# A change to a kernel

A Trainium2 kernel in raw Bass. Each change is traced through the code before it is run; then its result is given, and at the end why.

## The inputs

From the reference program:

~~~python
kernel_name = 'mk_audio_tower_d4_tok_audfeat512_r4_7ce488'
~~~

The reference program's inputs, by name, type and shape:

~~~text
x: float32 [4, 750, 128]
L0_tok_weight: float32 [128, 384]
L0_tok_bias: float32 [128]
L0_attn_expand: float32 [128, 544]
L0_attn_project: float32 [256, 128]
L0_attn_position_bias_mult: float32 []
L0_ffn_gfc1_w: float32 [128, 128]
L0_ffn_gfc1_b: float32 [128]
L0_ffn_gfc2_w: float32 [8, 128]
L0_ffn_gfc2_b: float32 [8]
L0_ffn_W1: float32 [512, 128]
L0_ffn_b1: float32 [512]
L0_ffn_W2: float32 [128, 512]
L0_ffn_b2: float32 [128]
L0_ffn_ln_g: float32 [128]
L0_ffn_ln_b: float32 [128]
L0_ffn_tv_W1: float32 [8, 512, 128]
L0_ffn_tv_b1: float32 [8, 512]
L0_ffn_tv_W2: float32 [8, 128, 512]
L0_ffn_tv_b2: float32 [8, 128]
L0_ffn_tv_ln_g: float32 [8, 128]
L0_ffn_tv_ln_b: float32 [8, 128]
L1_attn_Wq: float32 [128, 128]
L1_attn_bq: float32 [128]
L1_attn_Wk: float32 [128, 128]
L1_attn_bk: float32 [128]
L1_attn_Wv: float32 [128, 128]
L1_attn_bv: float32 [128]
L1_attn_Wo: float32 [128, 128]
L1_attn_bo: float32 [128]
L1_ffn_gate_Wk: float32 [128, 128]
L1_ffn_gate_bk: float32 [128]
L1_ffn_expert_queries: float32 [8, 128]
L1_ffn_Wqkv: float32 [8, 384, 128]
L1_ffn_bqkv: float32 [8, 384]
L1_ffn_Wo: float32 [8, 128, 128]
L1_ffn_bo: float32 [8, 128]
L1_ffn_g1: float32 [8, 128]
L1_ffn_be1: float32 [8, 128]
L1_ffn_W1: float32 [8, 512, 128]
L1_ffn_bf1: float32 [8, 512]
L1_ffn_W2: float32 [8, 128, 512]
L1_ffn_bf2: float32 [8, 128]
L1_ffn_g2: float32 [8, 128]
L1_ffn_be2: float32 [8, 128]
L2_attn_Wq: float32 [128, 128]
L2_attn_Wk: float32 [128, 128]
L2_attn_Wv: float32 [128, 128]
L2_attn_W1: float32 [16, 256]
L2_attn_b1: float32 [16]
L2_attn_W2: float32 [1, 16]
L2_attn_b2: float32 [1]
L2_ffn_attn_w: float32 [128, 1]
L2_ffn_attn_b: float32 [1]
L2_ffn_gate_w: float32 [128, 8]
L2_ffn_gate_b: float32 [8]
L2_ffn_w1: float32 [8, 128, 512]
L2_ffn_b1: float32 [8, 512]
L2_ffn_w2: float32 [8, 512, 128]
L2_ffn_b2: float32 [8, 128]
L3_attn_Wq: float32 [1024, 128]
L3_attn_Wk: float32 [1024, 128]
L3_attn_Wv: float32 [1024, 128]
L3_attn_Wo: float32 [128, 1024]
L3_ffn_gate_w: float32 [128, 8]
L3_ffn_gate_b: float32 [8]
L3_ffn_w1: float32 [8, 128, 256]
L3_ffn_b1: float32 [8, 256]
L3_ffn_w2: float32 [8, 256, 128]
L3_ffn_b2: float32 [8, 128]
~~~

## The kernel

This version passes the check below. Parts that the changes do not touch are left out, as marked.

~~~python
from contextlib import ExitStack, contextmanager
from dataclasses import dataclass
import concourse.bass as bass
from concourse import mybir
F32 = mybir.dt.float32
BF16 = mybir.dt.bfloat16
ALU = mybir.AluOpType
ACT = mybir.ActivationFunctionType
X = mybir.AxisListType.X
XY = mybir.AxisListType.XY
B, T_IN, D = 4, 750, 128
CONTEXT = 3
T = T_IN - CONTEXT + 1
P = 128
NT = (T + P - 1) // P
TP = NT * P
H0 = 3 * P
HALVES = ((0, H0), (H0, T))
E = 8
QK0 = 16
HD = D // E
F = 512
FT = F // P
F3 = 256
WINDOW = 128
PAD = WINDOW // 2
TPAD = TP + 2 * PAD
EPS = 1e-5
MERGE = 0.03
FAR = -1.0e30
W1_Q, W1_K, W1_V, W1_O, W1_BIAS, W1_END = 0, 128, 256, 384, 1536, 1545
WQ_BIAS, WQ_END = 384, 386
WR_O, WR_UP, WR_DOWN, WR_BIAS, WR_NORM, WR_END = 0, 128, 640, 1154, 1159, 1161
# ... lines 34 to 37 left out
CONST = [
# ... lines 39 to 45 left out
    ("q2", P), ("k2", P), ("v2", P), ("hq2", P), ("hk2", P), ("b1_2", 1), ("w2_2", 1),
    ("pool_w", 1), ("gate_w2", 8), ("gate_w3", 8),
]
ROWS = [
    ("tok_b", P), ("mult", 1), ("gfc2_b", 8), ("b2", P), ("tv_b2", E * P), ("ln_g", P),
    ("ln_b", P), ("bv1", P), ("bo1", P), ("b2_2", 1), ("pool_b", 1), ("gate_b2", 8), ("gate_b3", 8),
]
def offsets(parts):
    at, out = 0, {}
    for name, width in parts:
        out[name] = (at, width)
        at += width
    return out, at
# ... lines 59 to 65 stand in the diff
    "feat_ready", "feat_done",
    "tok_ready", "tok_done_v", "tok_done_a",
    "turned0", "turned1", "copied0", "copied1",
    "var_ready", "rstd_ready",
    "scores_ready", "max_ready", "probs_ready", "heads_ready",
# ... lines 71 to 76 left out
    "group_ready", "lifted", "fold_ready", "fold_done",
# ... lines 78 to 86 left out
class Tally:
# ... lines 88 to 96 left out
    def take(self, name, count=1):
        self.n[name] = self.n.get(name, 0) + count
        return self.now(name)
    @contextmanager
    def loop(self, eng, name, turns, entered):
        before = dict(self.n)
        eng.sem_inc(entered, 1)
# ... lines 104 to 111 left out
LANES = 2
def in_turns(first, second):
    for _ in first:
        next(second)
    assert next(second, None) is None
@dataclass
class Lane:
# ... lines 119 to 137 left out
    def xT_(self):
# ... lines 139 to 147 left out
LAYER0 = Attention(NT, lambda u: causal_keys(u % NT), 0.25, "rel")
# ... lines 149 to 153 left out
PLACE = 32
GROUP = P // PLACE
UNITS = 2 * E * NT
HALF = GROUP * NT
BLOCKS = UNITS // SIDE
LEAD = 6
# ... lines 160 to 176 left out
def expert_steps(e):
# ... lines 178 to 188 left out
    now, before, after, keys = e < RUN, e > 0, e + 1 < RUN, e + 2 < RUN
    peaks = [("peak", e, 1, i) for i in range(LEAD, HALF)] if now else []
    if after:
        peaks += [("peak", e + 1, 0, i) for i in range(HALF)] + [("peak", e + 1, 1, i) for i in range(LEAD)]
    peaks = iter(peaks)
# ... lines 194 to 263 left out
TANH_SLOTS = 3
# ... lines 265 to 287 left out
def last_attention_cost(i):
    tiles = [last_entry(i - lag)[2] for lag in (0, SPREAD_LAG, WEIGH_LAG)]
    fill, spread, weigh = (0 if u is None else u + 1 for u in tiles)
# ... lines 291 to 368 left out
def audio_tower(nc, A, per_turn):
    with ExitStack() as ctx:
        def sb(name, shape, dt=F32):
            return ctx.enter_context(nc.sbuf_tensor(name, shape, dt))
        S = {name: ctx.enter_context(nc.semaphore(name)) for name in SEMAPHORES}
        ps = ctx.enter_context(nc.psum_tensor("ps", [P, 8, 512], F32))
        const = sb("const", [P, CONST_END])
        rows = sb("rows", [P, ROWS_END])
# ... lines 377 to 382 left out
        xT = sb("xT", [P, TP + CONTEXT - 1])
# ... lines 384 to 388 left out
        xnT = sb("xnT", [P, TPAD])
        attT = sb("attT", [P, TP])
        QT = sb("QT", [P, 2, TP])
        KT = sb("KT", [P, 2, TP])
        V = sb("V", [P, NT + 1, D])
        hid = sb("hid", [P, FT, TP])
        masked = sb("masked", [P, 2, TP])
        probs = sb("probs", [P, 2, TP])
        probsT = sb("probsT", [P, 6, P])
        merged = sb("merged", [P, 2 * F])
# ... lines 399 to 411 left out
        spread = sb("spread", [P, P])
# ... lines 413 to 417 left out
        maskb = sb("maskb", [P, 3 * P], BF16)
        identb = sb("identb", [P, P], BF16)
        V32_0 = sb("V32", [P, NT, E, PLACE])
        peaks = sb("peaks", [P, 2, NT, GROUP])
        peaks2 = sb("peaks2", [P, 2, NT, SHIFT, GROUP], BF16)
        rsum = sb("rsum", [P, 2, 3 * GROUP])
        add_w = sb("add_w", [P, 64])
        hqb = sb("hqb", [P, TP // 8])
        lng = sb("lng", [P, P])
        lnb = sb("lnb", [P, P])
        pool_w = sb("pool_w", [P, P])
# ... lines 429 to 441 left out
        keyT = q_room[:, 0:TPAD]
        X_END = TP + CONTEXT - 1
        M_END = X_END + 2 * F
# ... lines 445 to 447 left out
        lanes = (Lane(0, xT=xT[:, :], h=h, xn=xn, x1=x1, y=y, xnT=xnT[:, :], merged=merged[:, :],
                      merged_b2=merged_b2[:, :], spread=spread[:, :], **of_lane[0]),
                 Lane(1, xT=parts_room[:, 0:X_END], h=tokens(q_room[:, TPAD:TPAD + TP]),
                      xn=tokens(q_room[:, TPAD + TP:TPAD + 2 * TP]), x1=tokens(k_room[:, 0:TP]),
                      y=tokens(k_room[:, TP:2 * TP]), xnT=k_room[:, 2 * TP:2 * TP + TPAD],
                      merged=parts_room[:, X_END:M_END], merged_b2=parts_room[:, M_END:M_END + P],
                      spread=parts_room[:, M_END + P:M_END + 2 * P], **of_lane[1]))
# ... lines 455 to 475 left out
        def C(name):
            at, width = CONST_AT[name]
            return const[:, at:at + width]
        def R(name):
            at, width = ROWS_AT[name]
            return rows[:, at:at + width]
        ident, ones = C("ident"), C("ones")
        xT_ = xnT[:, PAD:PAD + TP]
        onerow = const[0:1, CONST_AT["ones"][0]:CONST_AT["ones"][0] + P]
        def row(ap):
            return ap[0:1]
        def tile_of(ap, t):
            return ap[:, t * P:(t + 1) * P]
        def flat(ap):
            return ap[:, :, :].rearrange("p t d -> p (t d)")
# ... lines 491 to 517 left out
        tails = (
            TailLane(0, h=h, hn=tokens(piece(q_room, 0)), xn=xn, xT=xT_, QT=(QT[:, 0, :], QT[:, 1, :]),
                     V=(V[:, 0:NT, :], x1[:, :, :]), probs=(probs[:, 0, :], probs[:, 1, :]), probsT=probsT[:, :, :],
                     **lane_small(0)),
            TailLane(1, h=tokens(piece(k_room, 0)), hn=tokens(piece(k_room, 1)), xn=tokens(piece(k_room, 2)),
                     xT=piece(k_room, 3), QT=(piece(q_room, 1), piece(q_room, 2)),
                     V=(tokens(piece(q_room, 3)), y[:, :, :]), probs=(piece(parts_room, 0), piece(parts_room, 1)),
# ... lines 525 to 537 left out
        more_probsT = tokens(shared[:, SPARE:SPARE + TP])
        more_probs = shared[:, SPARE + TP:SPARE + 2 * TP]
        def last_probs(lane, i):
            return (*lane.probs, more_probs)[LAST_UNIT[i] % 3]
# ... lines 542 to 545 left out
        def mask_ap(spec, u):
            n = spec.keys(u)
            at = CONST_AT[spec.mask][0] + (NT - 1 - u % NT) * P
            return cut(const[:, at:at + n], n)
        block = ctx.enter_context(nc.Block())
# ... lines 551 to 561 stand in the diff
            def load_wq(x):
                x %= E
                sp.dma_start(wq[:, 0:WQ_BIAS], A["l1"][x, :, 0:W1_O]).then_inc(S["wq_loaded"], 16)
                sp.dma_start(wq[:, WQ_BIAS:WQ_END], A["l1"][x, :, W1_BIAS:W1_BIAS + 2]).then_inc(S["wq_loaded"], 16)
            def load_wr(x):
                x %= E
                sp.dma_start(wr[:, :], A["l1"][x, :, W1_O:W1_END]).then_inc(S["wr_loaded"], 16)
                sp.dma_start(bv[:, :], A["l1_rows"][x, 0:P].rearrange("(p o) -> p o", o=1)).then_inc(S["wr_loaded"], 16)
                sp.dma_start(wrow[:, P:6 * P], A["l1_rows"][x, P:6 * P].partition_broadcast(P))\
                    .then_inc(S["wr_loaded"], 16)
            def load_x(b):
                lane = lanes[b % LANES]
                sp.wait_ge(S["x_free"], n.take("x_free"))
                sp.dma_start(lane.xT[:, 0:T_IN], A["xT"][b, :, :]).then_inc(S[f"x_loaded{lane.k}"], 16)
            def spill(first):
                for b in range(first, first + LANES):
                    sp.wait_ge(S["h_ready"], n.take("h_ready"))
                    sp.dma_start(saved["h"][b, :, :], flat(lanes[b % LANES].h)).then_inc(S["h_spilled"], 16)
                    if b + LANES < B:
                        load_x(b + LANES)
                for b in range(first, first + LANES):
                    sp.wait_ge(S["front_done"], n.take("front_done"))
                    sp.dma_start(saved["xn"][b, :, :], flat(lanes[b % LANES].xn)).then_inc(S["front_spilled"], 16)
                    sp.dma_start(saved["xT"][b, :, :], lanes[b % LANES].xT_).then_inc(S["front_spilled"], 16)
                sp.wait_ge(S["h_spilled"], n.take("h_spilled", 16 * LANES))
                sp.wait_ge(S["front_spilled"], n.take("front_spilled", 32 * LANES))
                sp.sem_inc(S["lane_free"], LANES)
            def spill_merged(b):
                sp.wait_ge(S["merged"], n.take("merged"))
                sp.dma_start(saved["h"][b, :, :], flat(h)).then_inc(S["merged_spilled"], 16)
                sp.wait_ge(S["merged_spilled"], n.take("merged_spilled", 16))
            def load_hn(b):
                sp.dma_start(flat(tails[b % 2].hn), saved["h"][b, :, :]).then_inc(S[f"hn_loaded_{b % 2}"], 16)
# ... lines 595 to 602 left out
            def experts():
                for e in range(-1, RUN + 1):
# ... lines 605 to 608 left out
                    for what, *at in expert_steps(e):
                        n.take("ring_done", ENTRIES.get(what, 0))
                        if what == "values" and at[1] == 1:
# ... lines 612 to 617 left out
                            if first_of_stage(x + 1):
                                sp.dma_start(xT_, saved["xT"][batch_of(x + 1), :, :]).then_inc(S["xt_loaded"], 16)
                            if first_of_stage(e - 1):
                                spill_merged(batch_of(e - 2))
                                sp.dma_start(flat(h), saved["h"][batch_of(e - 1), :, :]).then_inc(S["h_loaded"], 16)
# ... lines 623 to 629 left out
                        elif what == "merge" and at[1] == 0 and e < RUN:
                            sp.wait_ge(S["wr_free"], n.take("wr_free"))
                            load_wr(e)
                            if first_of_stage(e):
                                sp.wait_ge(S["base_ready"], n.now("base_ready"))
                                sp.dma_start(flat(xn), saved["xn"][batch_of(e), :, :]).then_inc(S["base_loaded"], 16)
                            if e == RUN - 1:
                                sp.wait_ge(S["ring_done"], n.now("ring_done"))
                                load_hn(0)
                                load_hn(1)
# ... lines 640 to 645 stand in the diff
            for b in range(0, B, LANES):
                spill(b)
            experts()
            spill_merged(STAGES[-1])
            sp.sem_inc(S["out_free_0"], 1)
            def store(b):
# ... lines 652 to 654 left out
                sp.dma_start(A["out"][b, 0:full, :].rearrange("(t p) d -> p t d", p=P), lane.h[:, 0:NT - 1, :])\
                    .then_inc(S["h_stored"], 16)
                sp.dma_start(A["out"][b, full:T, :], lane.h[0:T - full, NT - 1, :]).then_inc(S["h_stored"], 16)
                sp.wait_ge(S["h_stored"], n.take("h_stored", 32))
                sp.sem_inc(S[f"out_free_{k}"], 1)
            sp.wait_ge(S["shared_free"], n.take("shared_free"))
            sp.dma_start(third_w, A["l3"].rearrange("e p n -> p e n")).then_inc(S["third_loaded"], 16)
# ... lines 662 to 664 left out
            sp.dma_start(fourth_w, A["l4"].rearrange("e p n -> p e n")).then_inc(S["fourth_loaded"], 16)
# ... lines 666 to 675 left out
        def _(pool):
# ... lines 677 to 683 left out
            def over(ap):
                return ap.unsqueeze(1).to_broadcast([P, NT, D])
            def split():
                pool.wait_ge(S["rounded_ready"], n.take("rounded_ready"))
                pool.sem_inc(S["parts_ready"], 1)
# ... lines 689 to 703 left out
            def experts():
                pool.wait_ge(S["front_done"], n.take("front_done", B))
                pool.wait_ge(S["lane_free"], n.take("lane_free", LANES + B))
# ... lines 707 to 717 left out
                for e in range(-1, RUN + 1):
# ... lines 719 to 727 left out
                    for what, *at in expert_steps(e):
# ... lines 729 to 734 left out
                        elif what == "norm2" and at[1] == 4:
                            pool.wait_ge(S["y_normed"], n.take("y_normed"))
                            affine(y, R_G2, R_BE2, "y_affine")
                            pool.sem_inc(S["wr_free"], 1)
            def front(lane):
                for norms in (2, 1, 0, 0, 2, 1, 0):
                    power(norms, lane)
                    yield
# ... lines 743 to 749 left out
        def _(pe):
# ... lines 751 to 765 left out
            def feat(blocks, rhs, wait=True):
                base = n.now("feat_done")
                i = 0
                for w in blocks:
                    m = w.shape[1]
                    for lo, hi in HALVES:
                        if i >= 4:
                            pe.wait_ge(S["feat_done"], base + (i - 3))
                        pe.matmul(ps[0:m, i % 4, 0:hi - lo], w, rhs[:, lo:hi], start=True, stop=True)\
                            .then_inc(S["feat_ready"], 1)
                        i += 1
                n.take("feat_done", i)
                if wait:
                    pe.wait_ge(S["feat_done"], n.now("feat_done"))
            def tok(tiles, products, done, width=D):
                base = n.now(done)
                for t in range(tiles):
                    if t >= 4:
                        pe.wait_ge(S[done], base + (t - 3))
# ... lines 785 to 789 left out
            def attention(spec, query, key, value, dv):
                def scores(u):
                    keys = spec.keys(u)
                    width = keys if keys <= 512 else keys // 2
                    parts = range(keys // width)
                    masked_by = maskb[:, 0:2 * P] if spec.product_mask == "band" else None
                    for a in parts:
                        mm = pe.matmul(ps[:, 2 * (u % 2) + a, 0:width], query(u), key(u)[:, a * width:(a + 1) * width],
                                       start=True, stop=masked_by is None,
                                       skip_group_check=True)
                    if masked_by is not None:
                        left = min(masked_by.shape[1], keys)
                        for a in parts:
                            lo, hi = max(a * width, keys - left), (a + 1) * width
                            if lo < hi:
                                at = lo - (keys - left)
                                mm = pe.matmul(ps[:, 2 * (u % 2) + a, lo - a * width:width], identb[:, :],
                                               masked_by[:, at:at + hi - lo], start=False, stop=True,
                                               skip_group_check=True)
                    mm.then_inc(S["scores_ready"], 1)
                def spread_out(u):
                    pe.wait_ge(S["probs_ready"], n.take("probs_ready"))
                    tiles = key_tiles(spec.keys(u))
                    for half in range(2):
                        for j in tiles[3 * half:3 * half + 3]:
                            mm = pe.transpose(ps[:, 4 + half, (j % 3) * P:(j % 3 + 1) * P],
                                              probs[:, u % 2, j * P:(j + 1) * P], ident)
                        if tiles[3 * half:]:
                            mm.then_inc(S[f"turned{half}"], 1)
                def weigh(u):
                    tiles = key_tiles(spec.keys(u))
                    for j in tiles:
                        if j % 3 == 0:
                            pe.wait_ge(S[f"copied{j // 3}"], n.take(f"copied{j // 3}"))
                        mm = pe.matmul(ps[:, 6 + u % 2, 0:dv], probsT[:, j, :], value(u, j),
                                       start=(j == 0), stop=(j == len(tiles) - 1))
                    mm.then_inc(S["heads_ready"], 1)
                scores(0)
                scores(1)
                for u in range(spec.units):
                    spread_out(u)
                    if u + 2 < spec.units:
                        scores(u + 2)
                    weigh(u)
            def fuse(heads):
                base, at = n.now("fuse_done"), {}
# ... lines 836 to 851 left out
            def experts():
# ... lines 853 to 956 left out
                def keys(x, i):
# ... lines 958 to 964 left out
                    pe.matmul(out[:, 0:hi - lo], w, xT_[:, lo:hi], start=True, stop=True).then_inc(S["ring_ready"], 1)
# ... lines 966 to 997 left out
                        elif what == "keys":
                            keys(*at)
                        elif what == "values":
                            values(*at)
# ... lines 1002 to 1022 stand in the diff
                    pe.wait_ge(S[operand_ready], n.take(operand_ready))
                pe.wait_ge(S[x_loaded], n.take(x_loaded, 16))
                tw = C("tok_w")
                tok(NT, lambda t: [(onerow, row(R("tok_b")))] +
# ... lines 1027 to 1039 stand in the diff
                tok(NT, lambda t: [(tile_of(hid[:, 2, :], t), pj[:, 0:P]), (tile_of(attT, t), pj[:, P:2 * P])],
                    "tok_done_v")
                yield
                turn_x(lane)
                feat([C("gfc1")], xT_)
                yield
                operand()
                pe.matmul(ps[:, 4, 0:8], lane.spread[:, :], C("gfc2"), start=True, stop=True)\
# ... lines 1048 to 1051 left out
                pe.matmul(ps[:, 5 + lane.k, :], ident, C("w1w2")[:, 0:F], start=False, stop=True)\
# ... lines 1053 to 1055 left out
                if lane.k == 0:
                    pe.wait_ge(S["first_merged"], n.take("first_merged", LANES))
# ... lines 1058 to 1063 left out
                feat([C("rope_qa"), C("rope_qb"), C("rope_ka"), C("rope_kb")], xT_, False)
                vrow = row(C("valid"))
                tok(NT + 1, lambda t: [(vrow[:, t * P:(t + 1) * P], row(R("bv1"))), (tile_of(lane.xnT, t), C("v1"))],
                    "tok_done_a")
                pe.wait_ge(S["feat_done"], n.now("feat_done"))
                operand()
                attention(LAYER1, lambda u: tile_of(QT[:, 0, :], u), lambda u: keyT[:, u * P:(u + 2) * P],
                          lambda u, j: V[:, u + j, :], D)
                operand()
                yield
                turn_x(lane)
                feat([C("gate_k")], xT_)
# ... lines 1076 to 1082 stand in the diff
                def operand(k):
                    pe.wait_ge(S[f"operand_ready_{k}"], n.take(f"operand_ready_{k}"))
                def turn(lane, k, bank):
                    pe.wait_ge(S[f"normed_{k}"], n.take(f"normed_{k}"))
                    for half in range(2):
                        for t in range(3):
                            mm = pe.transpose(ps[:, bank + half, t * P:(t + 1) * P], lane.xn[:, 3 * half + t, :], ident)
# ... lines 1090 to 1093 left out
                def done(k, count):
                    if count > 0:
                        pe.wait_ge(S[f"feat_done_{k}"], base[k] + count)
# ... lines 1097 to 1214 left out
                def last(lane, k, i):
# ... lines 1216 to 1224 left out
                    def spread(half):
# ... lines 1226 to 1311 left out
                def bias(lane, k, i):
# ... lines 1313 to 1361 left out
        def _(act):
            n = Tally("scalar", per_turn)
            def turned(dst):
                act.wait_ge(S["turned1"], n.take("turned1"))
                act.activation(dst[:, H0:T], ps[:, 5, 0:T - H0], ACT.Copy).then_inc(S["copied1"], 1)
# ... lines 1367 to 1371 left out
            def feat(blocks, half_sum=half_sum):
                i = 0
                for func, dst, opts in blocks:
                    for half, (lo, hi) in enumerate(HALVES):
                        act.wait_ge(S["feat_ready"], n.take("feat_ready"))
                        more = {"accum_out": half_sum[:, half:half + 1]} if "sums" in opts else {}
                        for out in [dst] + opts.get("also", []):
                            last = act.activation(out[:, lo:hi], ps[0:dst.shape[0], i % 4, 0:hi - lo], func,
                                                  bias=opts.get("bias", 0.0), scale=opts.get("scale", 1.0), **more)
                        last.then_inc(S["feat_done"], 1)
                        i += 1
# ... lines 1383 to 1385 left out
            def values(dst, tiles=NT):
                for t in range(tiles):
                    act.wait_ge(S["tok_ready"], n.take("tok_ready"))
                    act.activation(dst[:, t, :], ps[:, 4 + t % 4, 0:D], ACT.Copy).then_inc(S["tok_done_a"], 1)
            def attention(spec):
                def exponentials(u):
                    act.wait_ge(S["max_ready"], n.take("max_ready"))
                    keys = spec.keys(u)
                    src = masked[:, u % 2, 0:keys] if spec.mask else scores_ap(u, keys)
                    dst = probs[:, u % 2, 0:keys] if spec.mask else cut(probs[:, u % 2, 0:keys], keys)
                    act.activation(dst, src, ACT.Exp, bias=neg_top[:, u % 2:u % 2 + 1],
                                   scale=1.0 if spec.mask else spec.scale,
                                   accum_out=total[:, u % 4:u % 4 + 1]).then_inc(S["probs_ready"], 1)
                def copy_half(u):
                    tiles = len(key_tiles(spec.keys(u)))
                    if tiles > 3:
                        act.wait_ge(S["turned1"], n.take("turned1"))
                        act.activation(flat(probsT[:, 3:tiles, :]), ps[:, 5, 0:(tiles - 3) * P], ACT.Copy)\
                            .then_inc(S["copied1"], 1)
                exponentials(0)
                exponentials(1)
                for u in range(spec.units):
                    copy_half(u)
                    if u + 2 < spec.units:
                        exponentials(u + 2)
# ... lines 1411 to 1413 left out
            def fuse(heads):
                for i, (what, e) in enumerate(fuse_steps(heads)):
                    act.wait_ge(S["fuse_ready"], n.take("fuse_ready"))
                    dst = natural[:, e % 2, :] if what == "turned" else fused[:, e, :]
                    act.activation(dst, ps[:, i % 4, 0:dst.shape[1]], ACT.Copy).then_inc(S["fuse_done"], 1)
            def experts():
# ... lines 1420 to 1424 left out
                def halves(dst, func, **more):
                    for lo, hi in HALVES:
                        src = entry()
                        act.activation(dst[:, lo:hi], src[:, 0:hi - lo], func, **more).then_inc(S["ring_done"], 1)
                def scores(u):
# ... lines 1430 to 1432 left out
                    act.activation(probs_ring(u)[0:m, 0:hi - lo], src[0:m, 0:hi - lo], ACT.Exp,
                                   scale=float(HD) ** -0.5).then_inc(S["ring_done"], 1)
# ... lines 1435 to 1443 left out
                def lifts(half):
                    lo, hi = HALVES[half]
                    act.wait_ge(S["group_ready"], n.take("group_ready"))
                    act.activation(lift[:, lo:hi], ps[:, 6, 0:hi - lo], ACT.Copy).then_inc(S["lifted"], 1)
                def keys(x, i):
# ... lines 1449 to 1452 left out
                    bias = wq[:, WQ_BIAS + i // 2:WQ_BIAS + i // 2 + 1]
# ... lines 1454 to 1469 left out
                for e in range(-1, RUN + 1):
                    for what, *at in expert_steps(e):
# ... lines 1472 to 1481 left out
                        elif what == "turn_att":
                            halves(attT, ACT.Identity, bias=bv[:, 0:1])
                        elif what == "turn_x1":
                            halves(attT, ACT.Identity, scale=wr[:, WR_NORM:WR_NORM + 1],
                                   bias=wr[:, WR_NORM + 1:WR_NORM + 2])
                        elif what == "up":
                            gelu(hid[:, at[1] % FT, :], at[1] // FT, WR_BIAS + at[1] % FT)
                        elif what == "down":
                            gelu(down_out, at[1], WR_BIAS + FT)
# ... lines 1491 to 1508 stand in the diff
                    act.activation(V[:, t, :], ps[:, 4 + t % 4, 0:P], ACT.Copy).then_inc(S["tok_done_a"], 1)
                attention(LAYER0)
                turned(attT)
                n.take("tok_ready", NT)
                yield
                turned_x(lane)
                feat([(ACT.Relu, hid[:, 0, :], {"bias": C("gfc1_b"), "sums": True})], lane.half_sum)
                yield
                n.take("tok_ready")
                act.wait_ge(S["tok_ready"], n.take("tok_ready"))
                act.activation(lane.merged[:, 0:F], ps[:, 5 + lane.k, :], ACT.Copy).then_inc(S["first_merged"], 1)
                yield
                feat([(ACT.Relu, hid[:, f, :], {"bias": lane.merged_b1[:, f:f + 1]}) for f in range(FT)])
                n.take("tok_ready", NT)
                yield
                turned_x(lane)
                rb = C("rope_bias")
                feat([(ACT.Identity, hid[:, i, :], {"bias": rb[:, i:i + 1]}) for i in range(4)])
                values(V, NT + 1)
                attention(LAYER1)
                yield
                turned_x(lane)
                feat([(ACT.Identity, hid[:, 0, :], {"bias": C("gate_kb")})])
# ... lines 1532 to 1538 stand in the diff
                used = {}
                def feat(k, dst, src, func, **more):
                    act.wait_ge(S[f"feat_ready_{k}"], n.take(f"feat_ready_{k}"))
                    act.activation(dst, src, func, **more).then_inc(S[f"feat_done_{k}"], 1)
                def turn(lane, k, bank):
                    act.wait_ge(S[f"turned1_{k}"], n.take(f"turned1_{k}"))
                    act.activation(lane.xT[:, H0:T], ps[:, bank + 1, 0:T - H0], ACT.Copy)\
                        .then_inc(S[f"copied1_{k}"], 1)
                def mixed(lane, k, part):
                    for i in range(4 * part, min(4 * part + 4, 6)):
                        lo, hi = HALVES[i % 2]
                        src = ps[:, 5 + i % 3, 0:hi - lo]
                        if i // 2 == 0:
                            feat(k, lane.probs[0][:, lo:hi], src, ACT.Identity, bias=C("b1_2"))
# ... lines 1553 to 1560 left out
                def add(lane, k, u, q):
# ... lines 1562 to 1570 left out
                    for i, (g, _) in enumerate(quad):
                        if q == 1 and u and i == 2:
                            exponentials(lane, k)
                        last = act.activation(tanh_buffers[4 * (s % TANH_SLOTS) + i][:, 0:T], lane.QT[1][:, 0:T], ACT.Tanh,
                                              bias=lane.hqb[:, u * (P // 8) + g:u * (P // 8) + g + 1])
                    if quad:
                        last.then_inc(S["hidden_ready"], 1)
# ... lines 1578 to 1592 left out
                def second(k, what, e, i):
                    first, bias = 2 * (FT + 1) * e, wts[:, e % 2, W2_BIAS:W2_END]
                    if what == "up2":
                        for at in (2 * i, 2 * i + 1):
                            half, f = divmod(at, FT)
                            lo, hi = HALVES[half]
                            feat(k, hid[:, f, lo:hi], ps[:, 4 + (first + at) % 4, 0:hi - lo], ACT.Gelu,
                                 bias=bias[:, f:f + 1])
                    else:
                        lo, hi = HALVES[i]
                        feat(k, outs2[e % 2][:, lo:hi], ps[:, 4 + (first + 2 * FT + i) % 4, 0:hi - lo], ACT.Gelu,
                             bias=bias[:, FT:FT + 1])
                def last(lane, k, i):
# ... lines 1606 to 1615 left out
                    if what == "score":
# ... lines 1617 to 1619 left out
                        act.activation(cut(last_probs(lane, i)[:, 0:keys], keys), slot_ap(entry, keys), ACT.Exp,
                                       bias=lane.neg_top[:, at:at + 1], scale=float(D) ** -0.5,
# ... lines 1622 to 1631 left out
                def fourth(lane, k, e, half):
                    lo, hi = HALVES[half]
                    tiles, bias = F3 // P, fourth_w[:, e, W4_BIAS:W4_END]
                    for f in range(tiles):
                        feat(k, planes4(lane, e, f)[:, lo:hi], ps[:, (4 * e + 2 * half + f) % 2, 0:hi - lo], ACT.Relu,
                             bias=bias[:, f:f + 1])
# ... lines 1638 to 1665 left out
        def _(v):
            n = Tally("vector", per_turn)
            def over(ap, tiles, width):
                return ap.unsqueeze(1).to_broadcast([P, tiles, width])
# ... lines 1670 to 1709 left out
            def attention(spec, dst):
                def peak(u):
                    v.wait_ge(S["scores_ready"], n.take("scores_ready"))
                    keys, i = spec.keys(u), u % 2
                    if spec.mask:
                        v.scalar_tensor_tensor(cut(masked[:, i, 0:keys], keys), scores_ap(u, keys), spec.scale,
                                               mask_ap(spec, u), ALU.mult, ALU.add)
                        v.drain()
                        v.tensor_reduce(top[:, i:i + 1], masked[:, i, 0:keys], X, ALU.max)
                    else:
                        v.tensor_reduce(top[:, i:i + 1], scores_ap(u, keys), XY if keys > 512 else X, ALU.max)
                    v.drain()
                    v.tensor_scalar(neg_top[:, i:i + 1], top[:, i:i + 1], -1.0 if spec.mask else -spec.scale,
                                    None, ALU.mult).then_inc(S["max_ready"], 1)
                def copy_half(u):
                    tiles = min(3, len(key_tiles(spec.keys(u))))
                    v.wait_ge(S["turned0"], n.take("turned0"))
                    v.tensor_copy(flat(probsT[:, 0:tiles, :]), ps[:, 4, 0:tiles * P]).then_inc(S["copied0"], 1)
                def divide(u):
                    v.reciprocal(rtotal[:, u % 2:u % 2 + 1], total[:, u % 4:u % 4 + 1])
                    v.drain()
                    v.wait_ge(S["heads_ready"], n.take("heads_ready"))
                    out, product, over_total = dst(u), ps[:, 6 + u % 2, 0:D], rtotal[:, u % 2:u % 2 + 1]
                    if spec.summed:
                        v.scalar_tensor_tensor(out, product, over_total, out, ALU.mult, ALU.add)
                    else:
                        v.tensor_scalar(out, product, over_total, None, ALU.mult)
                peak(0)
                peak(1)
                for u in range(spec.units):
                    copy_half(u)
                    if u + 2 < spec.units:
                        peak(u + 2)
                    divide(u)
                v.drain()
            def gating_parts(tiles, over_all, lg, lg2, ex, pick, cand, m1, gates, of=""):
# ... lines 1746 to 1766 left out
                step(v.tensor_tensor(L2, L, wide(M), ALU.subtract).then_inc(S[logits_ready], 1))
# ... lines 1768 to 1785 left out
            def experts():
# ... lines 1787 to 1804 left out
                def divide(g):
# ... lines 1806 to 1811 left out
                    for a in range(2):
                        last = v.tensor_tensor(
# ... lines 1814 to 1818 left out
                    last.then_inc(S["peak_done"], 1)
                    if g == 1:
                        v.drain().then_inc(S["att_ready"], 1)
                def add_product(base):
                    v.wait_ge(S[base], n.take(base))
# ... lines 1824 to 1827 left out
                def merge(x, i):
# ... lines 1829 to 1836 left out
                    if i == 2:
                        last = v.drain()
                        if x % E == E - 1:
                            last.then_inc(S["merged"], 1)
                for e in range(-1, RUN + 1):
                    for what, *at in expert_steps(e):
# ... lines 1843 to 1855 left out
                        elif what == "norm2":
                            pieces = norm_parts(y, y) if at[1] == 0 else pieces
                            next(pieces)
                            if at[1] == 4:
# ... lines 1860 to 1905 stand in the diff
                def ready():
                    v.drain().then_inc(S[f"operand_ready{lane.k}"], 1)
                for t in range(NT):
                    v.wait_ge(S["tok_done_a"], n.take("tok_done_a"))
                    v.bn_stats(lane.stats[:, t, :], h[:, t, :])
                n.take("tok_ready", NT)
                norm(h, x1, True, lane)
# ... lines 1913 to 1920 stand in the diff
                v.tensor_tensor(V[:, 0:NT, :], V[:, 0:NT, :], y[:, :, :], ALU.mult)
                ready()
                attention(LAYER0, lambda u: att[:, u, :])
                ready()
                turned(attT)
                tok_measured(lambda t, product: v.tensor_tensor(h[:, t, :], product[:, 0:D], h[:, t, :], ALU.add), h,
                             lane)
# ... lines 1928 to 1933 stand in the diff
                v.tensor_scalar(lane.spread[:, :], ones, pooled[:, 0:1], 1.0 / T, ALU.mult, ALU.mult)
                ready()
                yield
                v.wait_ge(S["tok_ready"], n.take("tok_ready"))
                v.tensor_tensor(g8[:, :], ps[:, 4, 0:8], R("gfc2_b"), ALU.add).then_inc(S["tok_done_v"], 1)
                v.drain()
                v.tensor_tensor(diagonals, ident.unsqueeze(1).to_broadcast([P, E, P]),
# ... lines 1941 to 1945 left out
                v.wait_ge(S["tasks_loaded"], 16)
# ... lines 1947 to 1972 left out
                for i, dst in ((0, QT[:, 0, 0:T]), (2, keyT[:, PAD:PAD + T])):
                    v.wait_ge(S["feat_done"], n.take("feat_done", 4))
# ... lines 1975 to 1984 left out
                v.sem_inc(S["h_ready"], 1)
# ... lines 1986 to 1998 left out
            def tail():
# ... lines 2000 to 2016 left out
                def turn(lane, k, bank):
                    v.wait_ge(S[f"turned0_{k}"], n.take(f"turned0_{k}"))
                    v.tensor_copy(lane.xT[:, 0:H0], ps[:, bank, 0:H0]).then_inc(S[f"copied0_{k}"], 1)
# ... lines 2020 to 2022 left out
                def mixed(lane, k, part):
# ... lines 2024 to 2028 left out
                            v.tensor_tensor(pairs[:, lo:hi, :], parts_of[:, lo:hi, :], over(C("onehot8"), hi - lo, 8),
                                            ALU.mult)
# ... lines 2031 to 2035 left out
                    for i in (6, 7):
                        v.wait_ge(S[f"tok_ready_{k}"], n.take(f"tok_ready_{k}"))
                        some = slice(3 * (i - 6), 3 * (i - 6) + 3)
                        v.tensor_copy(flat(lane.V[0][:, some, :]), ps[:, 5 + i % 3, 0:H0]).then_inc(S[f"tok_done_{k}"], 1)
# ... lines 2040 to 2045 left out
                def peak(lane, k):
# ... lines 2047 to 2052 left out
                    v.tensor_tensor(neg_top, R("b2_2"), top, ALU.subtract).then_inc(S[f"max_ready_{k}"], 1)
# ... lines 2054 to 2121 left out
                def last(lane, k, i):
# ... lines 2123 to 2154 left out
                def down4(lane, k, e, half):
# ... lines 2156 to 2158 left out
                    for i in range(3):
                        t = 3 * half + i
                        last = v.scalar_tensor_tensor(lane.h[:, t, :], ps[:, 2 + half, i * P:(i + 1) * P],
# ... lines 2162 to 2211 left out
def _layout(a):
# ... lines 2213 to 2230 left out
    const = {
# ... lines 2232 to 2254 left out
        "hq2": np.tile(a["L2_attn_W1"][:, :D].T, (1, 8)), "hk2": np.tile(a["L2_attn_W1"][:, D:].T, (1, 8)),
# ... lines 2256 to 2258 left out
    rows = {
# ... lines 2260 to 2307 left out
~~~

## The check

Each version is built for the chip and then run in the instruction-level simulator with its race detector on. The run must end, and the outputs must be finite and agree with the reference within bounds. A version can fail by a data race, a semaphore race, a deadlock, NaN or inf, wrong values, a read of memory that it has not written, or a refusal by the build. The simulator fills memory that was never written with NaN and refuses most reads of bytes that still belong to an earlier tile.

## Change 1, to the kernel above

~~~diff
--- before.py
+++ after.py
@@ -59,7 +59,7 @@
 CONST_AT, CONST_END = offsets(CONST)
 ROWS_AT, ROWS_END = offsets(ROWS)
 SEMAPHORES = [
-    "loop_entered", "consts_loaded", "tasks_loaded", "decay_ready", "setup_done", "x_loaded0", "x_loaded1", "x_free", "lane_free",
+    "tok_loaded", "ends_cleared", "consts_loaded", "tasks_loaded", "decay_ready", "x_loaded0", "x_loaded1", "x_free", "lane_free",
     "operand_ready0", "operand_ready1", "xn_turned", "xn_copied", "first_merged", "h_stored", "h_ready", "front_done", "h_spilled", "front_spilled",
     "xt_loaded", "base_loaded", "merged", "merged_spilled", "h_loaded", "wts_free", "wts_loaded0", "wts_loaded1",
     "operand_ready",
@@ -551,11 +551,19 @@
         @block.sync
         def _(sp):
             n = Tally("sync", per_turn)
-            sp.dma_start(const[:, :], A["const"]).then_inc(S["consts_loaded"], 16)
-            sp.dma_start(rows[:, :], A["rows"].broadcast_to([P, ROWS_END])).then_inc(S["consts_loaded"], 16)
-            sp.dma_start(flat(hid)[:, 0:2 * E * P], A["merge_rows"].broadcast_to([P, 2 * E * P]))\
-                .then_inc(S["consts_loaded"], 16)
+            tok_end = CONST_AT["tok_w"][0] + CONST_AT["tok_w"][1]
+            sp.sem_inc(S["x_free"], LANES)
             sp.sem_inc(S["lane_free"], LANES)
+            sp.dma_start(const[:, 0:tok_end], A["const"][:, 0:tok_end]).then_inc(S["tok_loaded"], 16)
+            sp.dma_start(rows[0:1, 0:P], A["rows"][:, 0:P]).then_inc(S["tok_loaded"], 16)
+            def load_consts():
+                sp.dma_start(const[:, tok_end:CONST_END], A["const"][:, tok_end:CONST_END])\
+                    .then_inc(S["consts_loaded"], 16)
+                sp.dma_start(rows[:, P:ROWS_END], A["rows"][:, P:ROWS_END].broadcast_to([P, ROWS_END - P]))\
+                    .then_inc(S["consts_loaded"], 16)
+                for lane, at in zip(lanes, (0, E * P)):
+                    sp.dma_start(lane.merged, A["merge_rows"][:, at:at + E * P].broadcast_to([P, E * P]))\
+                        .then_inc(S["consts_loaded"], 16)
             def load_second(e):
                 sp.wait_ge(S["wts_free"], n.take("wts_free"))
                 sp.dma_start(wts[:, e % 2, 0:W2_END], A["l2"][e, :, :]).then_inc(S[f"wts_loaded{e % 2}"], 16)
@@ -640,6 +648,7 @@
                 n.take("wr_free")
             for b in range(LANES):
                 load_x(b)
+            load_consts()
             sp.dma_start(tv[:, :, :], A["tv"]).then_inc(S["tasks_loaded"], 16)
             load_wq(0)
             load_wr(0)
@@ -1002,21 +1011,26 @@
                 n.take("lifted", BLOCKS // NT * RUN)
                 pe.wait_ge(S["ring_done"], n.now("ring_done"))
                 pe.wait_ge(S["peak_done"], n.now("peak_done"))
-            pe.wait_ge(S["setup_done"], 1)
-            pe.transpose(ps[:, 0, 0:P], C("q2"), ident)
-            pe.transpose(ps[:, 0, P:2 * P], C("k2"), ident)
-            pe.transpose(ps[:, 0, 2 * P:3 * P], C("v1"), ident)
-            pe.matmul(ps[:, 0, 3 * P:3 * P + 1], row(R("bv1")), onerow[:, 0:1], start=True, stop=True)\
-                .then_inc(S["fold_ready"], 1)
-            pe.wait_ge(S["fold_done"], 1)
-            pe.matmul(ps[:, 1, 0:P], probs[:, 0, 0:P], C("hq2"), start=True, stop=True)
-            pe.matmul(ps[:, 1, P:2 * P], probs[:, 0, P:2 * P], C("hk2"), start=True, stop=True)
-            pe.matmul(ps[:, 1, 2 * P:3 * P], probs[:, 0, 0:P], probs[:, 0, P:2 * P], start=True, stop=True)
-            pe.matmul(ps[:, 1, 3 * P:4 * P], probs[:, 0, 2 * P:3 * P], C("o1"), start=True, stop=True)
-            pe.matmul(ps[0:1, 2, 0:P], probs[:, 0, 3 * P:3 * P + 1], C("o1"), start=True, stop=True)\
-                .then_inc(S["fold_ready"], 1)
-            pe.wait_ge(S["fold_done"], 2)
-            def front(lane):
+            def fold():
+                pe.wait_ge(S["consts_loaded"], 64)
+                pe.transpose(ps[:, 0, 0:P], C("q2"), ident)
+                pe.transpose(ps[:, 0, P:2 * P], C("k2"), ident)
+                pe.transpose(ps[:, 0, 2 * P:3 * P], C("v1"), ident)
+                pe.matmul(ps[:, 0, 3 * P:3 * P + 1], row(R("bv1")), onerow[:, 0:1], start=True, stop=True)
+                pe.transpose(ps[0:QK0, 1, 0:P], C("expand_q"), ident)
+                pe.transpose(ps[0:QK0, 1, P:2 * P], C("expand_k"), ident).then_inc(S["fold_ready"], 1)
+                pe.wait_ge(S["fold_done"], 1)
+                pe.matmul(ps[:, 1, 0:P], probs[:, 0, 0:P], C("hq2"), start=True, stop=True)
+                pe.matmul(ps[:, 1, P:2 * P], probs[:, 0, P:2 * P], C("hk2"), start=True, stop=True)
+                pe.matmul(ps[:, 1, 2 * P:3 * P], probs[:, 0, 0:P], probs[:, 0, P:2 * P], start=True, stop=True)
+                pe.matmul(ps[:, 1, 3 * P:4 * P], probs[:, 0, 2 * P:3 * P], C("o1"), start=True, stop=True)
+                pe.matmul(ps[:, 2, 0:P], probs[0:QK0, 1, 0:P], probs[0:QK0, 1, P:2 * P], start=True, stop=True)
+                pe.matmul(ps[0:1, 3, 0:P], probs[:, 0, 3 * P:3 * P + 1], C("o1"), start=True, stop=True)\
+                    .then_inc(S["fold_ready"], 1)
+                pe.wait_ge(S["fold_done"], 2)
+            pe.wait_ge(S["tok_loaded"], 32)
+            pe.wait_ge(S["ends_cleared"], 1)
+            def front(lane, opening):
                 x_loaded, operand_ready = f"x_loaded{lane.k}", f"operand_ready{lane.k}"
                 xT_ = lane.xT_
                 def operand():
@@ -1027,13 +1041,14 @@
                     [(lane.xT[:, t * P + i:(t + 1) * P + i], tw[:, i * P:(i + 1) * P]) for i in range(CONTEXT)],
                     "tok_done_a")
                 yield
+                if opening:
+                    fold()
                 turn_x(lane)
-                feat([C("expand_q"), C("expand_k"), C("expand_lin"), C("expand_pre")], xT_, False)
+                feat([C("o1"), C("expand_lin"), C("expand_pre")], xT_, False)
                 tok(NT, lambda t: [(tile_of(xT_, t), C("expand_v"))], "tok_done_a", 2 * P)
                 pe.wait_ge(S["feat_done"], n.now("feat_done"))
                 operand()
-                attention(LAYER0, lambda u: QT[0:QK0, 0, u * P:(u + 1) * P], lambda u: KT[0:QK0, 0, :],
-                          lambda u, j: V[:, j, :], D)
+                attention(LAYER0, lambda u: tile_of(QT[:, 0, :], u), lambda u: xT_, lambda u, j: V[:, j, :], D)
                 operand()
                 turn(att)
                 pj = C("project")
@@ -1076,7 +1091,7 @@
                 tok(NT, lambda t: [(tile_of(hid[:, 0, :], t), C("queries"))], "tok_done_v", 8)
                 yield
             for b in range(0, B, LANES):
-                in_turns(front(lanes[0]), front(lanes[1]))
+                in_turns(front(lanes[0], b == 0), front(lanes[1], False))
             experts()
             def tail():
                 base = {}
@@ -1491,18 +1506,18 @@
                         elif what == "load_exp" and e < RUN:
                             load_exp()
                 n.take("stacks_loaded", 2 * len(Q_PARTS) * 16)
-            act.wait_ge(S["consts_loaded"], 48)
-            act.activation(C("rel"), C("rel"), ACT.Sigmoid, bias=R("mult")).then_inc(S["decay_ready"], 1)
-            def front(lane):
+            def front(lane, opening):
                 act.wait_ge(S["lane_free"], n.take("lane_free"))
                 for t in range(NT):
                     act.wait_ge(S["tok_ready"], n.take("tok_ready"))
                     act.activation(lane.h[:, t, :], ps[:, 4 + t % 4, 0:D], ACT.Relu).then_inc(S["tok_done_a"], 1)
                 act.sem_inc(S["x_free"], 1)
                 yield
+                if opening:
+                    act.wait_ge(S["consts_loaded"], 64)
+                    act.activation(C("rel"), C("rel"), ACT.Sigmoid, bias=R("mult")).then_inc(S["decay_ready"], 1)
                 turned_x(lane)
-                feat([(ACT.Copy, QT[0:QK0, 0, :], {}), (ACT.Copy, KT[0:QK0, 0, :], {}),
-                      (ACT.Copy, hid[:, 0, :], {}), (ACT.Gelu, hid[:, 1, :], {})])
+                feat([(ACT.Copy, QT[:, 0, :], {}), (ACT.Copy, hid[:, 0, :], {}), (ACT.Gelu, hid[:, 1, :], {})])
                 for t in range(NT):
                     act.wait_ge(S["tok_ready"], n.take("tok_ready"))
                     act.activation(lane.y[:, t, :], ps[:, 4 + t % 4, P:2 * P], ACT.Gelu)
@@ -1532,7 +1547,7 @@
                 n.take("tok_ready", NT)
                 yield
             for b in range(0, B, LANES):
-                in_turns(front(lanes[0]), front(lanes[1]))
+                in_turns(front(lanes[0], b == 0), front(lanes[1], False))
             gate_exponentials(B * NT, ex_all, lg2_all)
             experts()
             def tail():
@@ -1860,46 +1875,48 @@
                                 v.drain().then_inc(S["y_normed"], 1)
                         elif what == "merge":
                             merge(*at)
-            for buf in (xT, xnT, attT, add_w, keyT, lanes[1].xT, lanes[1].xnT):
-                v.memset(buf[:, :], 0.0)
-            v.memset(peaks[:, :, :, :], 0.0)
-            v.memset(V32_0[:, :, :, HD:PLACE], 0.0)
-            v.drain()
-            v.memset(V32_0[:, :, :, HD:HD + 1], 1.0)
-            for buf in (QT, KT, probs, masked):
-                v.memset(buf[:, :, :], 0.0)
-            v.drain()
-            v.wait_ge(S["consts_loaded"], 48)
-            v.tensor_copy(identb[:, :], ident)
-            v.tensor_copy(maskb[:, 0:2 * P], C("band"))
-            v.tensor_copy(maskb[:, 2 * P:3 * P], C("causal")[:, (NT - 1) * P:NT * P])
-            v.tensor_scalar(add_w[:, 32:40], C("onehot8"), C("w2_2"), None, ALU.mult)
-            v.tensor_scalar(pool_w[:, :], ones, C("pool_w"), None, ALU.mult)
-            for out, base, at in ((lng, R("ln_g"), 0), (lnb, R("ln_b"), E * P)):
-                tasks = flat(hid)[:, at:at + E * P]
-                for e in range(E):
-                    dst = out[:, :] if e == 0 else spread[:, :]
-                    v.tensor_tensor(dst, tasks[:, e * P:(e + 1) * P], base, ALU.subtract)
+            for lane in lanes:
+                v.memset(lane.xT[:, T_IN:], 0.0)
+            for buf in (xnT, keyT, lanes[1].xnT):
+                v.memset(buf[:, 0:PAD], 0.0)
+                v.memset(buf[:, PAD + T:TPAD], 0.0)
+            v.memset(attT[:, T:TP], 0.0)
+            for buf in (QT, KT, probs, masked, hid):
+                v.memset(buf[:, :, T:TP], 0.0)
+            v.drain().then_inc(S["ends_cleared"], 1)
+            def opening_consts():
+                v.wait_ge(S["consts_loaded"], 64)
+                v.wait_ge(S["fold_ready"], 1)
+                v.tensor_copy(probs[0:QK0, 1, 0:2 * P], ps[0:QK0, 1, 0:2 * P])
+                v.tensor_copy(probs[:, 0, 0:3 * P + 1], ps[:, 0, 0:3 * P + 1]).then_inc(S["fold_done"], 1)
+                v.tensor_copy(identb[:, :], ident)
+                v.tensor_copy(maskb[:, 0:2 * P], C("band"))
+                v.tensor_copy(maskb[:, 2 * P:3 * P], C("causal")[:, (NT - 1) * P:NT * P])
+                v.wait_ge(S["fold_ready"], 2)
+                for i, name in enumerate(("hq2", "hk2", "q2", "v1")):
+                    v.tensor_copy(C(name), ps[:, 1, i * P:(i + 1) * P])
+                v.tensor_copy(row(R("bv1")), ps[0:1, 3, 0:P])
+                v.tensor_copy(C("o1"), ps[:, 2, 0:P]).then_inc(S["fold_done"], 1)
+                v.wait_ge(S["decay_ready"], 1)
+                v.tensor_tensor(C("rel"), C("rel"), C("causal"), ALU.add)
+                v.drain()
+            def later_consts():
+                v.memset(add_w[:, :], 0.0)
+                v.memset(peaks[:, :, :, :], 0.0)
+                v.memset(V32_0[:, :, :, HD:PLACE], 0.0)
+                v.drain()
+                v.memset(V32_0[:, :, :, HD:HD + 1], 1.0)
+                v.tensor_scalar(add_w[:, 32:40], C("onehot8"), C("w2_2"), None, ALU.mult)
+                v.tensor_scalar(pool_w[:, :], ones, C("pool_w"), None, ALU.mult)
+                for out, base, lane in ((lng, R("ln_g"), lanes[0]), (lnb, R("ln_b"), lanes[1])):
+                    tasks = lane.merged.rearrange("p (e d) -> p e d", e=E)
+                    v.tensor_tensor(tasks, tasks, over(base, E, P), ALU.subtract)
                     v.drain()
-                    if e:
-                        v.tensor_tensor(out[:, :], out[:, :], spread[:, :], ALU.add)
-                        v.drain()
-                v.scalar_tensor_tensor(out[:, :], out[:, :], MERGE, base, ALU.mult, ALU.add)
-            v.drain()
-            v.memset(hid[:, :, :], 0.0)
-            v.wait_ge(S["decay_ready"], 1)
-            v.tensor_tensor(C("rel"), C("rel"), C("causal"), ALU.add)
-            v.drain().then_inc(S["setup_done"], 1)
-            v.sem_inc(S["x_free"], LANES)
-            v.sem_inc(S["wts_free"], 2)
-            v.wait_ge(S["fold_ready"], 1)
-            v.tensor_copy(probs[:, 0, 0:3 * P + 1], ps[:, 0, 0:3 * P + 1]).then_inc(S["fold_done"], 1)
-            v.wait_ge(S["fold_ready"], 2)
-            v.tensor_copy(C("v1"), ps[:, 1, 3 * P:4 * P])
-            v.tensor_copy(row(R("bv1")), ps[0:1, 2, 0:P])
-            for i, name in enumerate(("hq2", "hk2", "q2")):
-                last = v.tensor_copy(C(name), ps[:, 1, i * P:(i + 1) * P])
-            last.then_inc(S["fold_done"], 1)
+                    v.tensor_reduce(out[:, :], lane.merged.rearrange("p (e d) -> p d e", e=E), X, ALU.add)
+                    v.drain()
+                    v.scalar_tensor_tensor(out[:, :], out[:, :], MERGE, base, ALU.mult, ALU.add)
+                v.sem_inc(S["wts_free"], 2)
+                v.drain()
             def front(lane, b):
                 h, xn, x1, y, merged, g8, pooled, half_sum = (lane.h, lane.xn, lane.x1, lane.y, lane.merged, lane.g8,
                                                               lane.pooled, lane.half_sum)
@@ -1913,8 +1930,10 @@
                 norm(x1, xn, False, lane)
                 ready()
                 yield
+                if b == 0:
+                    opening_consts()
                 v.tensor_tensor(flat(h), flat(h), flat(x1), ALU.add)
-                v.wait_ge(S["feat_done"], n.take("feat_done", 8))
+                v.wait_ge(S["feat_done"], n.take("feat_done", 6))
                 v.tensor_tensor(hid[:, 2, 0:T], hid[:, 0, 0:T], hid[:, 1, 0:T], ALU.mult)
                 n.take("tok_ready", NT)
                 v.wait_ge(S["tok_done_a"], n.take("tok_done_a", NT))
@@ -1928,6 +1947,8 @@
                 norm(h, xn, True, lane)
                 ready()
                 yield
+                if b == 0:
+                    later_consts()
                 v.wait_ge(S["feat_done"], n.take("feat_done", 2))
                 v.tensor_tensor(pooled[:, 0:1], half_sum[:, 0:1], half_sum[:, 1:2], ALU.add)
                 v.drain()
~~~

### Trace

1. The hunks in order.
- Semaphore list: `loop_entered` and `setup_done` go; `tok_loaded` and `ends_cleared` come.
- Sync opening: `const` and `rows` are each split in two DMAs; `merge_rows` goes to `lane.merged` of both lanes instead of `hid`; `x_free` is raised by sync.
- Sync: `load_consts()` follows the two `load_x`.
- PE: `fold` becomes a function in lane 0's second stage, with two more transposes (bank 1), an `expand_q`/`expand_k` product in bank 2 and the bias in bank 3. LAYER0 then uses `C("o1")` and `xT_` in place of QT/KT of 16 rows.
- ACT: the sigmoid moves to the second stage; `feat` has three blocks.
- Vector: memsets are narrowed to ends; constants are split into `opening_consts` and `later_consts`; `feat_done` is taken as 6.

2. Opening counts. `tok_loaded` gets two DMAs, 32, and PE waits 32. `consts_loaded` gets const, rows and two merged DMAs, 64, and PE, ACT and Vector all wait 64. The Trainium skill's DMA page says that only the full count means that all data landed; every printed wait uses the full count. Whether pool waits on `consts_loaded` or a removed name is in left-out lines; no printed line does so.

3. Does the first `tok` read only loaded data? It reads `onerow` (`ones`), `tok_w` and `row(R("tok_b"))`. `tok_b` is first in ROWS, columns 0 to 127, and partition 0 is loaded. Where `ones` stands relative to `tok_w` is in left-out lines 39 to 45. `ident` is first used in `fold`, after `consts_loaded` 64.

4. `x_free`. Sync raises it by 2, then waits 1 and 2 in its own order. ACT raises it to 3 and 4 after each lane's stage 0, and the load of batch 2 waits 3. ACT cannot raise it before the x loads that its input needs. `lane_free` is unchanged.

5. Do the narrowed memsets leave unwritten bytes? T is 748, TP 768, TPAD 896, X_END 770.
- `lane.xT`: DMA fills 0 to 749, memset 750 to 769; the last `tok` slice ends at 5*128+128+2 = 770.
- `xnT`, `keyT`, lane 1 `xnT`: 0 to 63 and 812 to 895 are cleared, the middle 748 is filled by the turns in the two `xnT` and by Vector's writes to `keyT[:, PAD:PAD + T]` in `keyT`; `tok(NT + 1, ...)` ends at 896.
- `attT`, `QT`, `hid`: 748 to 767 cleared, 0 to 747 written by `HALVES`.
- `probs`, `masked`: exponentials and peaks write 0 to `keys`, and `spread_out` reads only `key_tiles(spec.keys(u))`.
- `KT[0:QK0, 0, :]` is no longer written by `front`; LAYER0 reads `xT_` and LAYER1 `keyT`. Any later reader of KT is in left-out lines.

The DMA, ACT and memset regions are disjoint columns, so they need no order. PE reads wait `ends_cleared` 1, which rides on a Vector drain.

6. Order of the generators. `in_turns` runs lane 0 stage 0, lane 1 stage 0, then lane 0 stage 1. So PE enters `fold` after both `tok` calls, ACT the sigmoid after both relu sets, Vector `opening_consts` after both norms. Can they wait on each other? PE waits `fold_done` 1; Vector first needs lane 1's `tok_done_a`, which ACT gives after PE's already issued products. Vector then waits `fold_ready` 1, copies, and gives `fold_done` 1. PE gives `fold_ready` 2, Vector `fold_done` 2. `decay_ready` comes from ACT, which waits only for the constants there. No cycle appears.

7. Banks in `fold`. First part writes banks 0 and 1. Vector copies `ps[0:QK0, 1, 0:2 * P]` and then bank 0 with the increment; PE writes bank 1 again only after that. VectorE is strict FIFO by the Trainium skill's PSUM page, and the increment is on the later copy. However FIFO issue alone is not a completion claim: the TensorE page states in-order completion for MATMULs, not for VectorE copies. The 16-row copy of 256 columns comes first and the 385-column copy second. Could the first still be reading when the second ends? The VectorE page describes a flush after each operation before the next starts, for its default gap, but warns that this is not a visibility fence for a same-engine read. Here the waiter is PE behind the later instruction's semaphore, and the streaming pipe is one; the reads of the first operand are issued before the second's. The old fold had the same form, with several copies under one `last.then_inc`, and nothing in the new lines makes the order weaker.

Second part writes bank 1 in four quarters, bank 2 and bank 3 row 0. Each product is a complete group with `start=True`; the bits that it clears in the bank touch no open sum. Vector reads all three banks after `fold_ready` 2 and PE reuses them after `fold_done` 2. The earlier `tok` products use banks 4 to 7 only, so ACT and PE do not meet there.

8. Is the algebra right? `transpose` of `expand_q` [128,16] gives [16,128]. The product with lhsT = Wq^T and rhs = Wk^T is Wq Wk^T, call it M, stored in `C("o1")`. `feat` gives M^T X^T in QT, and scores are its transpose times X^T, X M X^T, the old q k^T. Scale 0.25 is untouched. The old copies had no bias, so nothing is lost. `o1` itself is read by the `v1` and `bv1` products before `fold_ready` 2, and Vector overwrites it after. No printed later read of `o1` exists. The four quarters go to `hq2`, `hk2`, `q2`, `v1`, matching columns 0, P, 2P, 3P.

Operands: lhsT `probs[0:QK0, 1, 0:P]` and its rhs both start at partition 0; output is 128 rows by 128 columns.

9. `feat` with three blocks: six halves, banks 0,1,2,3,0,1, waits base+1 and base+2 for i = 4 and 5. ACT gives six increments, Vector takes 6, PE takes `i` = 6. The tallies agree, and the scores start only after `feat_done` is full.

10. `rel`: ACT writes under `consts_loaded`, Vector adds `causal` after `decay_ready`, then drains; LAYER0's `peak` reads it later on Vector. `identb` and `maskb` are written before the instruction that raises `fold_done` 2, and PE waits for that.

11. `later_consts`. `lane.merged` is 2*F = 1024 = E*P columns, so both DMAs and the `p (e d)` view fit. `tasks - base`, drain, reduction over e by the `p d e` view, drain, times MERGE plus base: the old sum. Can ACT overwrite `lane.merged` first? ACT writes it after a `tok_ready` from the matmul in bank `5 + lane.k`; lane 0's matmul needs `lane.spread` and Vector's `g8`, which follow `later_consts` on Vector. Lane 1's turn comes later still. Lane 1's merged columns start at X_END, beyond its xT.

`add_w`, `peaks` and `V32_0` are cleared with drains before the overlapping writes of columns 32 to 39 and HD. `wts_free` now rises in the third stage; its waiters are `load_second` calls, none printed ahead of the `spill` loop. Experts begin after all fronts, so the late memsets precede their readers.

12. Weighing. No failure follows from the printed lines. The open places are the column order of CONST for `ones`, pool's hidden waits, and a hidden reader of KT. The riskiest new access is `C("o1")` being overwritten by M while still a weight; `v.wait_ge(S["fold_ready"], 2)` closes it on one side and `pe.wait_ge(S["fold_done"], 2)` on the other. The forecast is a pass.

Verdict before the run: it passes the check (chance of passing: 80 in 100).

### Result

The version passed the check.

## Why change 1 passed

A near version failed with a data race:

~~~text
RaceCondition: Single-core race (core 0)
READ(xT) without proper synchronization with prior op WRITE(xT) which is DVE instruction #1, but this READ is only synchronized with DVE instructions through #0.
Prior Instruction I-39113 : DVE Memset out=[dt.float32@xT_set+750:[[770, 128], [1, 20]]] mode=Const constant=0 
Current Instruction I-2128 :  PE Matmult out=[dt.float32@ps_set+2560:[[4096, 128], [1, 128]]] in=[dt.float32@const_set+272:[[8405, 128], [1, 128]], dt.float32@xT_set+640:[[770, 128], [1, 128]]] start_tensor_calc=False stop_tensor_calc=False tile_size=(128, 128) tile_position=(0, 0) 
~~~

From that version to this one:

~~~diff
--- before.py
+++ after.py
@@ -60,5 +60,5 @@
 ROWS_AT, ROWS_END = offsets(ROWS)
 SEMAPHORES = [
-    "tok_loaded", "consts_loaded", "tasks_loaded", "decay_ready", "x_loaded0", "x_loaded1", "x_free", "lane_free",
+    "tok_loaded", "ends_cleared", "consts_loaded", "tasks_loaded", "decay_ready", "x_loaded0", "x_loaded1", "x_free", "lane_free",
     "operand_ready0", "operand_ready1", "xn_turned", "xn_copied", "first_merged", "h_stored", "h_ready", "front_done", "h_spilled", "front_spilled",
     "xt_loaded", "base_loaded", "merged", "merged_spilled", "h_loaded", "wts_free", "wts_loaded0", "wts_loaded1",
@@ -1030,4 +1030,5 @@
                 pe.wait_ge(S["fold_done"], 2)
             pe.wait_ge(S["tok_loaded"], 32)
+            pe.wait_ge(S["ends_cleared"], 1)
             def front(lane, opening):
                 x_loaded, operand_ready = f"x_loaded{lane.k}", f"operand_ready{lane.k}"
@@ -1883,4 +1884,5 @@
             for buf in (QT, KT, probs, masked, hid):
                 v.memset(buf[:, :, T:TP], 0.0)
+            v.drain().then_inc(S["ends_cleared"], 1)
             def opening_consts():
                 v.wait_ge(S["consts_loaded"], 64)
~~~

The easiest place to break was the start of the PE stream. The old kernel held PE at `pe.wait_ge(S["setup_done"], 1)`, raised by a Vector drain after all memsets. This change removes that wait; in the near version PE may begin once `tok_loaded` is 32, which counts only DMAs. `x_loaded` covers columns 0 to 749 of `xT`; columns 750 to 769 come from `v.memset(lane.xT[:, T_IN:], 0.0)`.

The near version lacked `ends_cleared`. Its message names that DVE Memset at `xT_set+750`, 20 wide, and a PE Matmult reading `xT_set+640`, 128 wide: slice t = 5, i = 0, output in bank 5 (2560/512). They share columns 750 to 767, and nothing ordered the pair. The kept lines are `v.drain().then_inc(S["ends_cleared"], 1)` and `pe.wait_ge(S["ends_cleared"], 1)`. One wait covers every memset before the drain, so the other cleared ends are ordered before PE too.

The rule comes from the skill overview: engines run in parallel and need a semaphore between them. The message applies it. What the unordered version does on a chip was not run.

The later moves hold through `consts_loaded` at 64, the two `fold_done` values and `decay_ready`.

The trace in hindsight. Step 5 decided it: "PE reads wait `ends_cleared` 1, which rides on a Vector drain" is the order whose absence the near run reports, and its columns 750 to 769 match the message. Step 12 ranked the overwrite of `C("o1")` as riskiest instead; that pair is closed by `fold_ready` 2 and `fold_done` 2.

Step 8, "No printed later read of `o1` exists": as written false, since `feat([C("o1"), C("expand_lin"), C("expand_pre")], xT_, False)` reads that slot, holding the product. The old weight is not read there.

Step 7 leans partly on "The old fold had the same form". Steps 2, 3, 5 and 11 left doubts on unprinted lines: pool's waits, the place of `ones`, a KT reader, `load_second` calls. The pass settles these for the simulator.

To carry over. When a setup barrier is split so that an engine may start on DMA counts alone, check every byte its first reads cover, and find a wait for the part that another engine's memset writes, such as the padding past the loaded columns.
